# A change to a kernel

A Trainium2 kernel in Tile for eight cores. Each change is traced through the code before it is run; then its result is given, and at the end why.

## The inputs

From the reference program:

~~~python
kernel_name = 'mk_seq_postln_d1_jaxref_r8_1cb8d7'
~~~

The reference program's inputs, by name, type and shape, before any split over the cores:

~~~text
L0_attn_hidden_states: bfloat16 [4, 256, 256]
L0_attn_ln_w: bfloat16 [256]
L0_attn_ln_b: bfloat16 [256]
L0_attn_W_in: bfloat16 [256, 1288]
L0_attn_dt_bias: bfloat16 [8]
L0_attn_A_log: bfloat16 [8]
L0_attn_D: bfloat16 [8]
L0_attn_norm_w: bfloat16 [512]
L0_attn_W_out: bfloat16 [512, 256]
L0_attn_fc1_w: bfloat16 [256, 1024]
L0_attn_fc1_b: bfloat16 [1024]
L0_attn_fc2_w: bfloat16 [1024, 256]
L0_attn_fc2_b: bfloat16 [256]
L0_ffn_w_fc: bfloat16 [640, 256]
L0_ffn_w_proj: bfloat16 [256, 640]
~~~

## The kernel

This version passes the check below.

~~~python
import contextlib
import concourse.bass as bass
import concourse.tile as tile
from concourse import mybir
AF = mybir.ActivationFunctionType
OP = mybir.AluOpType
BF = mybir.dt.bfloat16
F32 = mybir.dt.float32
PSUM = bass.MemoryType.PSUM
EPS = 1e-5
def input_shard_spec():
    every = ("core_a", "core_b", "hbm")
    return {
        "L0_attn_hidden_states": (("core_a", "core_b"), None, None),
        "L0_ffn_w_fc": (every, None),
        "L0_ffn_w_proj": (every, None),
    }
def kernel(tc, ins, outs):
    nc = tc.nc
    x_in = ins["L0_attn_hidden_states"].ap()
    out = outs[0]
    V, S, G, T, Y = nc.vector, nc.scalar, nc.gpsimd, nc.tensor, nc.sync
    with contextlib.ExitStack() as st:
        sb = st.enter_context(tc.sbuf_pool(name="sb", bufs=1))
        ps = st.enter_context(tc.tile_pool(name="ps", bufs=1, space=PSUM))
        st.enter_context(tc.manual_schedule())
        def sbt(shape, dt, name):
            return sb.tile(shape, dt, name=name)
        def bank(n, name, dt=F32):
            return ps.tile([128, 512 if dt == F32 else 1024], dt, name=name, tag=f"b{n}")
        def mm(o, l, r, start=False, stop=False):
            T.matmul(o, l, r, start=start, stop=stop, skip_group_check=True)
        x2 = sbt([128, 2, 256], BF, "x2")
        W = sbt([128, 2, 776], BF, "W")
        Wz = sbt([128, 2, 512], BF, "Wz")
        F1 = sbt([128, 2, 1024], BF, "F1")
        Wo = sbt([128, 4, 256], BF, "Wo")
        F2 = sbt([128, 8, 256], BF, "F2")
        wfs = sbt([80, 256], BF, "wfs")
        wps = sbt([32, 640], BF, "wps")
        rows = sbt([128, 16], BF, "rows")
        lw = sbt([128, 128], BF, "lw")
        rowb = sbt([128, 8], BF, "rowb")
        lwb = sbt([128, 128], BF, "lwb")
        lwc = sbt([128, 128], BF, "lwc")
        rowd = sbt([128, 256], BF, "rowd")
        w_in = ins["L0_attn_W_in"].ap().rearrange("(c p) n -> p c n", p=128)
        asum = sbt([128, 2], F32, "asum")
        asums = sbt([128, 8, 2], F32, "asums")
        qloc = sbt([128, 320], BF, "qloc")
        qf = sbt([128, 2, 8, 80], BF, "qf")
        qp = sbt([128, 8, 160], BF, "qp")
        every = sbt([128, 8, 256], BF, "every")
        V.memset(lw[:], 0.0)
        V.memset(rows[:], 0.0)
        V.memset(lwb[:], 0.0)
        V.memset(rowb[:], 0.0)
        V.memset(lwc[:], 0.0)
        V.memset(rowd[:], 0.0)
        Y.dma_start(out=x2[:], in_=x_in[0].rearrange("(h p) f -> p h f", p=128))
        S.dma_start(out=lw[0:2, :], in_=ins["L0_attn_ln_w"].ap().rearrange("(k p) -> k p", p=128))
        S.dma_start(out=lw[2:4, :], in_=ins["L0_attn_ln_b"].ap().rearrange("(k p) -> k p", p=128))
        S.preload_act_table_set("natural_log_exp_and_others")
        Y.dma_start(out=wfs[:], in_=ins["L0_ffn_w_fc"].ap())
        Y.dma_start(out=wps[:], in_=ins["L0_ffn_w_proj"].ap())
        Y.dma_start(out=W[:], in_=w_in[:, :, 512:1288])
        Y.dma_start(out=Wz[:], in_=w_in[:, :, 0:512])
        Y.dma_start(out=F1[:], in_=ins["L0_attn_fc1_w"].ap().rearrange("(c p) n -> p c n", p=128))
        Y.dma_start(out=Wo[:], in_=ins["L0_attn_W_out"].ap().rearrange("(c p) n -> p c n", p=128))
        Y.dma_start(out=F2[:], in_=ins["L0_attn_fc2_w"].ap().rearrange("(c p) n -> p c n", p=128))
        onesb = sbt([128, 128], BF, "onesb")
        G.memset(onesb[:], 1.0)
        ident = sbt([128, 128], BF, "ident")
        G.affine_select(ident[:], onesb[:], pattern=[[-1, 128]], compare_op=OP.is_equal, fill=0.0,
                        base=0, channel_multiplier=1)
        G.dma_start(out=rows[0:1, 0:8], in_=ins["L0_attn_A_log"].ap().unsqueeze(0))
        G.dma_start(out=rows[0:1, 8:16], in_=ins["L0_attn_dt_bias"].ap().unsqueeze(0))
        tri = sbt([128, 128], BF, "tri")
        G.affine_select(tri[:], onesb[:], pattern=[[1, 128]], compare_op=OP.is_ge, fill=0.0,
                        base=0, channel_multiplier=-1)
        G.dma_start(out=rowb[0:1, 0:8], in_=ins["L0_attn_D"].ap().unsqueeze(0))
        G.dma_start(out=rowd[0:1, :], in_=ins["L0_attn_fc2_b"].ap().unsqueeze(0))
        G.dma_start(out=lwc[0:8, :], in_=ins["L0_attn_fc1_b"].ap().rearrange("(k p) -> k p", p=128))
        G.dma_start(out=lwb[0:4, :], in_=ins["L0_attn_norm_w"].ap().rearrange("(c p) -> c p", p=128))
        half_g = G.partition_id() % 2
        cc = st.enter_context(tc.collective(replica_groups=[list(range(8))], sems=7,
                                            shared_outs=[asums[:], qf[:], qp[:], every[:]]))
        xown = sbt([128, 256], BF, "xown")
        G.tensor_copy(xown[:], x2[:, bass.ds(half_g, 1), :].rearrange("p a f -> p (a f)"))
        epst = sbt([128, 1], F32, "epst")
        V.memset(epst[:], EPS)
        tab = sbt([128, 2], F32, "tab")
        V.memset(tab[:, 0:1], 0.0)
        V.memset(tab[:, 1:2], 1.0)
        mhalf = sbt([128, 1], F32, "mhalf")
        V.memset(mhalf[:], -0.5)
        onesf = sbt([128, 128], F32, "onesf")
        V.memset(onesf[:], 1.0)
        half_v = V.partition_id() % 2
        ident2 = sbt([128, 128], BF, "ident2")
        V.tensor_scalar(ident2[:], ident[:], 2.0, None, op0=OP.mult)
        maskn = sbt([128, 128], BF, "maskn")
        V.tensor_scalar(maskn[:], tri[:], 1.0, 30000.0, op0=OP.subtract, op1=OP.mult)
        stri = sbt([128, 128], BF, "stri")
        V.tensor_tensor(stri[:], onesb[:], tri[:], op=OP.subtract)
        sel0 = ident[:, 0:1].to_broadcast([128, 128])
        mask4 = maskn[:].unsqueeze(1).to_broadcast([128, 4, 128])
        sm = bank(0, "sm")
        seg = [bank(1 + g, f"seg{g}") for g in range(2)]
        pt = [bank(4, "ptp", BF), bank(3, "pto", BF)]
        wt = bank(5, "wt", BF)
        wb = bank(7, "wb")
        pm = bank(6, "pm")
        pA = pm[:, 256:264]
        def warm(n, b):
            for _ in range(n):
                mm(b[:], ident[:], onesb[:].unsqueeze(1).to_broadcast([128, 4, 128]), start=True, stop=True)
        warm(5, wb)
        mm(pA, sel0, rows[:, 0:8], start=True, stop=True)
        for g in range(2):
            mm(seg[g][:], ident[:], mask4, start=True)
        for c in range(2):
            T.transpose(wt[:, c * 80:(c + 1) * 80], wfs[:, c * 128:(c + 1) * 128], ident[0:80, 0:80])
        mm(sm[:, 112:116], lw[:], ident[:, 0:4], start=True, stop=True)
        for c in range(5):
            T.transpose(wt[:, 160 + c * 32:192 + c * 32], wps[:, c * 128:(c + 1) * 128], ident[0:32, 0:32])
        st6 = sbt([128, 2, 6], F32, "st6")
        mv1 = sbt([128, 2, 2], F32, "mv1")
        for t in range(2):
            V.bn_stats(st6[:, t, :], x2[:, t, :])
        for t in range(2):
            V.bn_aggr(mv1[:, t, :], st6[:, t, :])
        rs1 = sbt([128, 2], F32, "rs1")
        Aneg = sbt([128, 8], F32, "Aneg")
        S.activation(rs1[:], mv1[:, :, 1], AF.Ln, bias=epst[:])
        S.activation(rs1[:], rs1[:], AF.Exp, scale=-0.5)
        S.activation(Aneg[:], pA, AF.Exp)
        S.preload_act_table_set("softplus")
        wT = sbt([128, 320], BF, "wT")
        xn = sbt([128, 2, 256], BF, "xn")
        for t in range(2):
            V.tensor_scalar(xn[:, t, :], x2[:, t, :], mv1[:, t, 0:1], rs1[:, t:t + 1], op0=OP.subtract, op1=OP.mult)
        lnf = sbt([128, 4], F32, "lnf")
        V.tensor_copy(lnf[:], sm[:, 112:116])
        V.tensor_copy(wT[:], wt[:, 0:320])
        pd = bank(5, "pd")
        for t in range(2):
            for c in range(2):
                T.transpose(pt[1][:, (t * 2 + c) * 128:(t * 2 + c + 1) * 128], xn[:, t, c * 128:(c + 1) * 128], ident[:])
        for c in range(2):
            T.transpose(pt[0][:, c * 128:(c + 1) * 128], xn[:, 0, c * 128:(c + 1) * 128], ident[:])
        mm(pd[:, 0:16], sel0, rows[:, 8:16].unsqueeze(1).to_broadcast([128, 2, 8]), start=True)
        warm(2, wb)
        hso = sbt([128, 2, 128], BF, "hso")
        hsp = sbt([128, 2, 128], BF, "hsp")
        for c in range(2):
            V.tensor_scalar(hso[:, c, :], pt[1][:, bass.ds(half_v * 256 + c * 128, 128)], lnf[:, c:c + 1], lnf[:, 2 + c:3 + c],
                            op0=OP.mult, op1=OP.add)
            S.activation(hsp[:, c, :], pt[0][:, c * 128:(c + 1) * 128], AF.Identity,
                         bias=lnf[:, 2 + c:3 + c], scale=lnf[:, c:c + 1])
        V.tensor_scalar(Aneg[:], Aneg[:], -1.0, None, op0=OP.mult)
        halfm = sbt([128, 1], F32, "halfm")
        V.tensor_copy(halfm[:], tab[:, bass.ds(half_v, 1)])
        V.tensor_reduce(asum[:], wT[:].rearrange("p (w n) -> p w n", w=2), mybir.AxisListType.X, OP.add,
                        apply_absolute_value=True)
        Wc = sbt([128, 2, 4, 2, 64], BF, "Wc")
        for c in range(2):
            G.tensor_copy(Wc[:, c].rearrange("p k g n -> p g k n"),
                          W[:, c, 256:768].rearrange("p (g k n) -> p g k n", g=2, k=4))
        pxb = bank(4, "pxb")
        for t in (0, 1):
            for c in range(2):
                mm(pd[:, t * 8:t * 8 + 8], (hso, hsp)[t][:, c, :], W[:, c, 768:776], stop=(t == 1 and c == 1))
                if t == 1 and c == 0:
                    mm(pm[:, 0:256], ident2[:], xown[:], start=True)
        for c in range(2):
            mm(pxb[:, 256:384], hso[:, c, :], W[:, c, 0:128], start=(c == 0))
        for c in range(2):
            mm(pxb[:, 384:512], W[:, c, 128:256], hso[:, c, :])
        for c in range(2):
            mm(pxb[:, 0:256], hsp[:, c, :], W[:, c, 0:256], stop=(c == 1))
        mm(sm[:, 96:98], onesf[:], asum[:], start=True, stop=True)
        pc = bank(7, "pc")
        for k in range(4):
            for c in range(2):
                mm(pc[:, k * 128:(k + 1) * 128], Wc[:, c, k].rearrange("p g n -> p (g n)"), hso[:, c, :],
                   start=(k == 0 and c == 0), stop=(k == 3 and c == 1))
        dt = sbt([128, 16], F32, "dt")
        S.activation(dt[:], pd[:, 0:16], AF.Softplus)
        S.preload_act_table_set("exp_and_others")
        dtA = sbt([128, 2, 8], BF, "dtA")
        V.tensor_tensor(dtA[:], dt[:].rearrange("p (t h) -> p t h", t=2),
                        Aneg[:].unsqueeze(1).to_broadcast([128, 2, 8]), op=OP.mult)
        mm(sm[:, 48:56], sel0, rowb[:], start=True, stop=True)
        dtAn = sbt([128, 8], BF, "dtAn")
        V.tensor_scalar(dtAn[:], dtA[:, 0, :], -1.0, None, op0=OP.mult)
        mm(sm[:, 72:80], stri[:], dtA[:, 1, :], start=True, stop=True)
        xbs = sbt([128, 512], BF, "xbs")
        V.tensor_copy(xbs[:, 256:512], pxb[:, 256:512])
        ew = sbt([128, 8], F32, "ew")
        Db = sbt([128, 8], F32, "Db")
        xo = xbs[:, 256:384].rearrange("p (g q) -> p g q", g=2)
        xp = xbs[:, 0:128].rearrange("p (g q) -> p g q", g=2)
        CT = sbt([128, 4, 128], BF, "CT")
        V.tensor_copy(CT[:], pc[:].rearrange("p (k i) -> p k i", k=4))
        V.tensor_copy(xbs[:, 0:256], pxb[:, 0:256])
        S.activation(ew[:], sm[:, 72:80], AF.Exp)
        wp = sbt([128, 8], F32, "wp")
        V.scalar_tensor_tensor(wp[:], dt[:, 8:16], halfm[:], ew[:], op0=OP.mult, op1=OP.mult)
        asl = sbt([128, 2], F32, "asl")
        V.tensor_copy(asl[:], sm[:, 96:98])
        for g in range(2):
            for k in range(4):
                h = g * 4 + k
                mm(seg[g][:, k * 128:(k + 1) * 128], dtA[:, 0, h:h + 1].to_broadcast([128, 128]), tri[:])
            mm(seg[g][:], tri[:], dtAn[:, g * 4:g * 4 + 4].unsqueeze(2).to_broadcast([128, 4, 128]), stop=True)
        def headmul(eng, dst, src, sc):
            eng.tensor_tensor(dst, src.unsqueeze(2).to_broadcast([128, 2, 4, 64]),
                              sc.rearrange("p (g k) -> p g k", g=2).unsqueeze(3).to_broadcast([128, 2, 4, 64]),
                              op=OP.mult)
        th = sbt([128, 512], BF, "th")
        xdt = sbt([128, 2, 4, 64], BF, "xdt")
        headmul(G, xdt[:], xo, dt[:, 0:8])
        xw = sbt([128, 2, 4, 64], BF, "xw")
        headmul(G, xw[:], xp, wp[:])
        pg = [bank(3, "pg0"), bank(5, "pg1")]
        L = [sbt([128, 512], BF, f"L{g}") for g in range(2)]
        M = [sbt([128, 512], BF, f"M{g}") for g in range(2)]
        for g in range(2):
            mm(pg[g][:], xbs[g * 64:(g + 1) * 64, 384:512], CT[g * 64:(g + 1) * 64, :, :], start=True, stop=True)
            S.activation(L[g][:], seg[g][:], AF.Exp)
        S.activation(Db[:], sm[:, 48:56], AF.Copy)
        V.tensor_tensor(M[0][:], pg[0][:], L[0][:], op=OP.mult)
        V.tensor_tensor(M[1][:], pg[1][:], L[1][:], op=OP.mult)
        inc = cc.remote_dma_broadcast_einops(asums[:], asl[:], remote_sem=cc.sems[0], repeat="R p f -> S p R f")
        cc.wait_inc(cc.sems[0], inc, acquire=[asums[:]])
        pE = bank(7, "pE")
        for k in range(4):
            for g in range(2):
                h = g * 4 + k
                mm(pE[g * 64:(g + 1) * 64, k * 128:(k + 1) * 128], dtA[:, 0, h:h + 1].to_broadcast([128, 64]), tri[:],
                   start=(k == 0), stop=(k == 3))
        Dx = sbt([128, 2, 4, 64], BF, "Dx")
        headmul(G, Dx[:], xo, Db[:])
        E = sbt([128, 4, 128], BF, "E")
        S.activation(E[:], pE[:].rearrange("p (k i) -> p k i", k=4), AF.Exp)
        Ce = sbt([128, 4, 128], BF, "Ce")
        V.tensor_tensor(Ce[:], CT[:], E[:], op=OP.mult)
        S.preload_act_table_set("gelu_apprx_tanh_and_others")
        pz = bank(4, "pz")
        h1 = sbt([128, 8, 128], BF, "h1")
        ph = [bank(1, "ph0"), bank(2, "ph1")]
        def fc1(n):
            b, k = n // 4, n % 4
            for c in range(2):
                mm(ph[b][:, k * 128:(k + 1) * 128], F1[:, c, n * 128:(n + 1) * 128], hso[:, c, :],
                   start=(n == 0 and c == 0), stop=(k == 3 and c == 1))
        for n in range(4):
            fc1(n)
        for m in range(4):
            for c in range(2):
                mm(pz[:, m * 128:(m + 1) * 128], Wz[:, c, m * 128:(m + 1) * 128], hso[:, c, :],
                   start=(m == 0 and c == 0), stop=(m == 3 and c == 1))
        S.activation(th[:], pz[:], AF.Tanh, scale=0.5)
        pS = bank(7, "pS")
        for g in range(2):
            mm(pS[g * 64:(g + 1) * 64, 0:256], xbs[:, 128 + g * 64:192 + g * 64], xw[:, g].rearrange("p k q -> p (k q)"),
               start=True, stop=True)
        nb = sbt([128, 8], F32, "nb")
        mm(sm[:, 60:64], lwc[:], ident[:, 0:4], start=True)
        mm(sm[:, 56:60], lwb[:], ident[:, 0:4], stop=True)
        S.activation(nb[:], sm[:, 56:64], AF.Copy)
        for n in range(4):
            S.activation(h1[:, n, :], ph[0][:, n * 128:(n + 1) * 128], AF.Gelu_apprx_tanh, bias=nb[:, 4 + n:5 + n])
        Sp = sbt([128, 4, 64], BF, "Sp")
        V.tensor_copy(Sp[:], pS[:, 0:256].rearrange("p (k q) -> p k q", k=4))
        asr = sbt([128, 2], F32, "asr")
        V.tensor_reduce(asr[:], asums[:].rearrange("p r w -> p w r"), mybir.AxisListType.X, OP.add)
        zs = sbt([128, 512], BF, "zs")
        V.scalar_tensor_tensor(zs[:], th[:], 1.0, pz[:], op0=OP.add, op1=OP.mult)
        py = [bank(3, "py0"), bank(5, "py1")]
        def yt(g, k):
            return py[g][(k % 2) * 64:(k % 2 + 1) * 64, (k // 2) * 128:(k // 2 + 1) * 128]
        for g in range(2):
            for k in range(4):
                mm(yt(g, k), xdt[:, g, k, :], M[g][:, k * 128:(k + 1) * 128], start=(k < 2))
        mm(ph[1][:], lwc[:], ident[:, 4:8].unsqueeze(2).to_broadcast([128, 4, 128]), start=True)
        fc1(4)
        fc1(5)
        for g in range(2):
            for m in range(2):
                mm(py[g][:, m * 128:(m + 1) * 128], Dx[:, g, 2 * m:2 * m + 2, :].rearrange("p k q -> p (k q)"), ident[:])
        for g in range(2):
            gs = slice(g * 64, (g + 1) * 64)
            for k in range(4):
                mm(yt(g, k), Sp[gs, k, :], Ce[gs, k, :], stop=(k >= 2))
        fc1(6)
        fc1(7)
        S.activation(h1[:, 4:8, :], ph[1][:].rearrange("p (k i) -> p k i", k=4), AF.Gelu_apprx_tanh)
        N = 640 * 256
        thr = sbt([128, 4], F32, "thr")
        V.tensor_scalar(thr[:, 0:2], asr[:], 0.7 / N, 0.7e-5, op0=OP.mult, op1=OP.max)
        V.tensor_scalar(thr[:, 2:4], asr[:], -0.7 / N, -0.7e-5, op0=OP.mult, op1=OP.min)
        am = sbt([128, 2], F32, "am")
        ffs = sbt([128, 1], F32, "ffs")
        V.tensor_scalar(am[:], asr[:], 1.0 / N, 1e-5, op0=OP.mult, op1=OP.max)
        yg = sbt([128, 4, 128], BF, "yg")
        y2 = sbt([128, 4, 128], BF, "y2")
        sq = sbt([128, 256], BF, "sq")
        sst = sbt([128, 1], F32, "sst")
        for g in range(2):
            V.tensor_tensor(yg[:, 2 * g:2 * g + 2, :], py[g][:, 0:256].rearrange("p (m i) -> p m i", m=2),
                            zs[:, g * 256:(g + 1) * 256].rearrange("p (m i) -> p m i", m=2), op=OP.mult)
        for g in range(2):
            V.tensor_tensor(y2[:, 2 * g:2 * g + 2, :], yg[:, 2 * g:2 * g + 2, :], yg[:, 2 * g:2 * g + 2, :], op=OP.mult)
        for n in range(4):
            mm(pm[:, 0:256], h1[:, n, :], F2[:, n, :])
        mm(pm[:, 0:256], sel0, rowd[:])
        pq = bank(7, "pq")
        for n in range(4, 8):
            mm(pm[:, 0:256], h1[:, n, :], F2[:, n, :], stop=(n == 7))
            if n == 4:
                for c in range(4):
                    mm(pq[:, 0:1], y2[:, c, :], onesb[:, 0:1], start=(c == 0), stop=(c == 3))
        gt = sbt([128, 320], BF, "gt")
        lt = sbt([128, 320], BF, "lt")
        def ternary(w):
            ws = slice(w * 160, (w + 1) * 160)
            V.tensor_scalar(gt[:, ws], wT[:, ws], thr[:, w:w + 1], None, op0=OP.is_gt)
            V.tensor_scalar(lt[:, ws], wT[:, ws], thr[:, 2 + w:3 + w], None, op0=OP.is_lt)
            V.tensor_tensor(qloc[:, ws], gt[:, ws], lt[:, ws], op=OP.subtract)
        ternary(0)
        V.tensor_scalar(sst[:], pq[:, 0:1], 2048 * EPS, None, op0=OP.add)
        ternary(1)
        rms = sbt([128, 1], F32, "rms")
        for c in range(4):
            G.tensor_scalar(Wo[:, c, :], Wo[:, c, :], nb[:, c:c + 1], 512.0 ** 0.5, op0=OP.mult, op1=OP.mult)
        G.tensor_tensor(rms[:], sst[:], mhalf[:], op=OP.pow)
        inc = cc.remote_dma_broadcast_einops(qf[:], qloc[:, 0:160].rearrange("p (c f) -> p c f", c=2),
                                             remote_sem=cc.sems[1], repeat="R p c f -> S p c R f")
        cc.wait_inc(cc.sems[1], inc, acquire=[qf[:]])
        pmsb = sbt([128, 256], F32, "pmsb")
        S.activation(pmsb[:], pm[:, 0:256], AF.Copy)
        pa = bank(4, "pa")
        for c in range(4):
            mm(pa[:, 0:256], yg[:, c, :], Wo[:, c, :], start=(c == 0), stop=(c == 3))
        wb2 = bank(3, "wb2")
        warm(3, wb2)
        v = sbt([128, 256], F32, "v")
        vs = sbt([128, 1], F32, "vs")
        V.scalar_tensor_tensor(v[:], pa[:, 0:256], rms[:], pmsb[:], op0=OP.mult, op1=OP.add, accum_out=vs[:])
        vc = sbt([128, 256], BF, "vc")
        V.tensor_scalar(vc[:], v[:], 256.0, vs[:], op0=OP.mult, op1=OP.subtract)
        inc = cc.remote_dma_broadcast_einops(qp[:], qloc[:, 160:320], remote_sem=cc.sems[2], repeat="R p f -> S p R f")
        cc.wait_inc(cc.sems[2], inc, acquire=[qp[:]])
        G.tensor_scalar(ffs[:], am[:, 0:1], am[:, 0:1], 2.0 ** -16, op0=OP.mult, op1=OP.mult)
        G.tensor_tensor(ffs[:], ffs[:], am[:, 1:2], op=OP.mult)
        vm = sbt([128, 1], F32, "vm")
        G.tensor_scalar(vm[:], vs[:], -1.0 / 256, None, op0=OP.mult)
        px = bank(1, "px", BF)
        for c in range(2):
            T.transpose(px[:, c * 128:(c + 1) * 128], vc[:, c * 128:(c + 1) * 128], ident[:])
        vcT = sbt([128, 2, 128], BF, "vcT")
        V.tensor_copy(vcT[:], px[:, 0:256].rearrange("p (c i) -> p c i", c=2))
        ss2 = sbt([128, 1], F32, "ss2")
        rs2 = sbt([128, 1], F32, "rs2")
        S.activation(sq[:, 0:256], v[:], AF.Square, scale=-256.0, bias=vs[:], accum_out=ss2[:])
        x1 = sbt([128, 256], F32, "x1")
        fsc = sbt([128, 1], F32, "fsc")
        G.tensor_scalar(ss2[:], ss2[:], 2.0 ** -24, EPS, op0=OP.mult, op1=OP.add)
        G.tensor_tensor(rs2[:], ss2[:], mhalf[:], op=OP.pow)
        G.tensor_scalar(fsc[:], rs2[:], rs2[:], ffs[:], op0=OP.mult, op1=OP.mult)
        G.tensor_scalar(x1[:], v[:], vm[:], rs2[:], op0=OP.add, op1=OP.mult)
        h2 = sbt([128, 5, 128], BF, "h2")
        pf = [bank(2, "pf0"), bank(5, "pf1")]
        for n in range(5):
            b, o = (0, n) if n < 2 else (1, n - 2)
            dst = pf[b][:, o * 128:(o + 1) * 128]
            for c in range(2):
                mm(dst, qf[:, c].rearrange("p r f -> p (r f)")[:, n * 128:(n + 1) * 128], vcT[:, c, :], start=(o == 0 and c == 0),
                   stop=(n in (1, 4) and c == 1))
        warm(3, wb2)
        r2 = sbt([128, 5, 128], BF, "r2")
        S.activation(r2[:, 2:5, :], pf[1][:, 0:384].rearrange("p (a b) -> p a b", a=3), AF.Relu)
        S.preload_act_table_set("natural_log_exp_and_others")
        V.tensor_scalar(r2[:, 0:2, :], pf[0][:, 0:256].rearrange("p (a b) -> p a b", a=2), 0.0, None, op0=OP.max)
        V.tensor_tensor(h2[:, 0:2, :], r2[:, 0:2, :], r2[:, 0:2, :], op=OP.mult)
        V.tensor_tensor(h2[:, 2:5, :], r2[:, 2:5, :], r2[:, 2:5, :], op=OP.mult)
        pz2 = bank(7, "pz2")
        for n in range(5):
            mm(pz2[:, 0:256], h2[:, n, :], qp[:, :, n * 32:(n + 1) * 32], start=(n == 0), stop=(n == 4))
        v2 = sbt([128, 256], F32, "v2")
        V.scalar_tensor_tensor(v2[:], pz2[:, 0:256], fsc[:], x1[:], op0=OP.mult, op1=OP.add)
        st3 = sbt([128, 6], F32, "st3")
        V.bn_stats(st3[:], v2[:])
        mv3 = sbt([128, 2], F32, "mv3")
        V.bn_aggr(mv3[:], st3[:])
        rs3 = sbt([128, 1], F32, "rs3")
        S.activation(rs3[:], mv3[:, 1:2], AF.Ln, bias=epst[:])
        S.activation(rs3[:], rs3[:], AF.Exp, scale=-0.5)
        mine = sbt([128, 256], BF, "mine")
        V.tensor_scalar(mine[:], v2[:], mv3[:, 0:1], rs3[:], op0=OP.subtract, op1=OP.mult)
        outp = out.rearrange("b (h p) f -> p (b h) f", p=128)
        Y.dma_start(out=outp[:, 0, :], in_=mine[:])
        incs = []
        for p in range(4):
            rs = slice(p * 32, (p + 1) * 32)
            incs.append(cc.remote_dma_broadcast_einops(every[rs], mine[rs, :], remote_sem=cc.sems[3 + p],
                                                       repeat="R p f -> S p R f"))
        for p in range(4):
            rs = slice(p * 32, (p + 1) * 32)
            cc.wait_inc(cc.sems[3 + p], incs[p], acquire=[every[rs]])
            (S, Y)[p % 2].dma_start(out=outp[rs, 1:8, :], in_=every[rs, 1:8, :])
~~~

## The check

Each version is built for the chip and then run in the instruction-level simulator with its race detector on. The run must end, and the outputs must be finite and agree with the reference within bounds. A version can fail by a data race, a semaphore race, a deadlock, NaN or inf, wrong values, a read of memory that it has not written, or a refusal by the build. The simulator fills memory that was never written with NaN and refuses most reads of bytes that still belong to an earlier tile. Tile gives a tile its slot at its first write; tiles of one tag take their slots in the order in which the code first writes them, while other ready work may be reordered; a deadlock over slots is found when the kernel is built.

## Change 1, to the kernel above

~~~diff
--- before.py
+++ after.py
@@ -223,27 +223,27 @@
         headmul(G, xdt[:], xo, dt[:, 0:8])
         xw = sbt([128, 2, 4, 64], BF, "xw")
         headmul(G, xw[:], xp, wp[:])
-        pg = [bank(3, "pg0"), bank(5, "pg1")]
-        L = [sbt([128, 512], BF, f"L{g}") for g in range(2)]
-        M = [sbt([128, 512], BF, f"M{g}") for g in range(2)]
-        for g in range(2):
-            mm(pg[g][:], xbs[g * 64:(g + 1) * 64, 384:512], CT[g * 64:(g + 1) * 64, :, :], start=True, stop=True)
-            S.activation(L[g][:], seg[g][:], AF.Exp)
-        S.activation(Db[:], sm[:, 48:56], AF.Copy)
-        V.tensor_tensor(M[0][:], pg[0][:], L[0][:], op=OP.mult)
-        V.tensor_tensor(M[1][:], pg[1][:], L[1][:], op=OP.mult)
-        inc = cc.remote_dma_broadcast_einops(asums[:], asl[:], remote_sem=cc.sems[0], repeat="R p f -> S p R f")
-        cc.wait_inc(cc.sems[0], inc, acquire=[asums[:]])
         pE = bank(7, "pE")
         for k in range(4):
             for g in range(2):
                 h = g * 4 + k
                 mm(pE[g * 64:(g + 1) * 64, k * 128:(k + 1) * 128], dtA[:, 0, h:h + 1].to_broadcast([128, 64]), tri[:],
                    start=(k == 0), stop=(k == 3))
+        pg = [bank(3, "pg0"), bank(5, "pg1")]
+        L = [sbt([128, 512], BF, f"L{g}") for g in range(2)]
+        M = [sbt([128, 512], BF, f"M{g}") for g in range(2)]
+        for g in range(2):
+            mm(pg[g][:], xbs[g * 64:(g + 1) * 64, 384:512], CT[g * 64:(g + 1) * 64, :, :], start=True, stop=True)
+            S.activation(L[g][:], seg[g][:], AF.Exp)
+        E = sbt([128, 4, 128], BF, "E")
+        S.activation(E[:], pE[:].rearrange("p (k i) -> p k i", k=4), AF.Exp)
+        S.activation(Db[:], sm[:, 48:56], AF.Copy)
+        V.tensor_tensor(M[0][:], pg[0][:], L[0][:], op=OP.mult)
+        V.tensor_tensor(M[1][:], pg[1][:], L[1][:], op=OP.mult)
+        inc = cc.remote_dma_broadcast_einops(asums[:], asl[:], remote_sem=cc.sems[0], repeat="R p f -> S p R f")
+        cc.wait_inc(cc.sems[0], inc, acquire=[asums[:]])
         Dx = sbt([128, 2, 4, 64], BF, "Dx")
         headmul(G, Dx[:], xo, Db[:])
-        E = sbt([128, 4, 128], BF, "E")
-        S.activation(E[:], pE[:].rearrange("p (k i) -> p k i", k=4), AF.Exp)
         Ce = sbt([128, 4, 128], BF, "Ce")
         V.tensor_tensor(Ce[:], CT[:], E[:], op=OP.mult)
         S.preload_act_table_set("gelu_apprx_tanh_and_others")
@@ -269,41 +269,49 @@
         nb = sbt([128, 8], F32, "nb")
         mm(sm[:, 60:64], lwc[:], ident[:, 0:4], start=True)
         mm(sm[:, 56:60], lwb[:], ident[:, 0:4], stop=True)
-        S.activation(nb[:], sm[:, 56:64], AF.Copy)
+        V.tensor_copy(nb[:], sm[:, 56:64])
         for n in range(4):
             S.activation(h1[:, n, :], ph[0][:, n * 128:(n + 1) * 128], AF.Gelu_apprx_tanh, bias=nb[:, 4 + n:5 + n])
         Sp = sbt([128, 4, 64], BF, "Sp")
         V.tensor_copy(Sp[:], pS[:, 0:256].rearrange("p (k q) -> p k q", k=4))
         asr = sbt([128, 2], F32, "asr")
         V.tensor_reduce(asr[:], asums[:].rearrange("p r w -> p w r"), mybir.AxisListType.X, OP.add)
-        zs = sbt([128, 512], BF, "zs")
-        V.scalar_tensor_tensor(zs[:], th[:], 1.0, pz[:], op0=OP.add, op1=OP.mult)
-        py = [bank(3, "py0"), bank(5, "py1")]
-        def yt(g, k):
-            return py[g][(k % 2) * 64:(k % 2 + 1) * 64, (k // 2) * 128:(k // 2 + 1) * 128]
-        for g in range(2):
-            for k in range(4):
-                mm(yt(g, k), xdt[:, g, k, :], M[g][:, k * 128:(k + 1) * 128], start=(k < 2))
-        mm(ph[1][:], lwc[:], ident[:, 4:8].unsqueeze(2).to_broadcast([128, 4, 128]), start=True)
-        fc1(4)
-        fc1(5)
-        for g in range(2):
-            for m in range(2):
-                mm(py[g][:, m * 128:(m + 1) * 128], Dx[:, g, 2 * m:2 * m + 2, :].rearrange("p k q -> p (k q)"), ident[:])
-        for g in range(2):
-            gs = slice(g * 64, (g + 1) * 64)
-            for k in range(4):
-                mm(yt(g, k), Sp[gs, k, :], Ce[gs, k, :], stop=(k >= 2))
-        fc1(6)
-        fc1(7)
-        S.activation(h1[:, 4:8, :], ph[1][:].rearrange("p (k i) -> p k i", k=4), AF.Gelu_apprx_tanh)
         N = 640 * 256
         thr = sbt([128, 4], F32, "thr")
         V.tensor_scalar(thr[:, 0:2], asr[:], 0.7 / N, 0.7e-5, op0=OP.mult, op1=OP.max)
         V.tensor_scalar(thr[:, 2:4], asr[:], -0.7 / N, -0.7e-5, op0=OP.mult, op1=OP.min)
         am = sbt([128, 2], F32, "am")
         ffs = sbt([128, 1], F32, "ffs")
-        V.tensor_scalar(am[:], asr[:], 1.0 / N, 1e-5, op0=OP.mult, op1=OP.max)
+        gt = sbt([128, 320], BF, "gt")
+        lt = sbt([128, 320], BF, "lt")
+        ws = [slice(w * 160, (w + 1) * 160) for w in range(2)]
+        def compare(w):
+            V.tensor_scalar(gt[:, ws[w]], wT[:, ws[w]], thr[:, w:w + 1], None, op0=OP.is_gt)
+            V.tensor_scalar(lt[:, ws[w]], wT[:, ws[w]], thr[:, 2 + w:3 + w], None, op0=OP.is_lt)
+        def share(w):
+            V.tensor_tensor(qloc[:, ws[w]], gt[:, ws[w]], lt[:, ws[w]], op=OP.subtract)
+        compare(0)
+        zs = sbt([128, 512], BF, "zs")
+        V.scalar_tensor_tensor(zs[:], th[:], 1.0, pz[:], op0=OP.add, op1=OP.mult)
+        py = [bank(3, "py0"), bank(5, "py1")]
+        def yt(g, k):
+            return py[g][(k % 2) * 64:(k % 2 + 1) * 64, (k // 2) * 128:(k // 2 + 1) * 128]
+        for g in range(2):
+            for k in range(4):
+                mm(yt(g, k), xdt[:, g, k, :], M[g][:, k * 128:(k + 1) * 128], start=(k < 2))
+        for g in range(2):
+            for m in range(2):
+                mm(py[g][:, m * 128:(m + 1) * 128], Dx[:, g, 2 * m:2 * m + 2, :].rearrange("p k q -> p (k q)"), ident[:])
+        for g in range(2):
+            gs = slice(g * 64, (g + 1) * 64)
+            for k in range(4):
+                mm(yt(g, k), Sp[gs, k, :], Ce[gs, k, :], stop=(k >= 2))
+        mm(ph[1][:], lwc[:], ident[:, 4:8].unsqueeze(2).to_broadcast([128, 4, 128]), start=True)
+        fc1(4)
+        fc1(5)
+        fc1(6)
+        fc1(7)
+        S.activation(h1[:, 4:8, :], ph[1][:].rearrange("p (k i) -> p k i", k=4), AF.Gelu_apprx_tanh)
         yg = sbt([128, 4, 128], BF, "yg")
         y2 = sbt([128, 4, 128], BF, "y2")
         sq = sbt([128, 256], BF, "sq")
@@ -311,39 +319,38 @@
         for g in range(2):
             V.tensor_tensor(yg[:, 2 * g:2 * g + 2, :], py[g][:, 0:256].rearrange("p (m i) -> p m i", m=2),
                             zs[:, g * 256:(g + 1) * 256].rearrange("p (m i) -> p m i", m=2), op=OP.mult)
+        share(0)
         for g in range(2):
             V.tensor_tensor(y2[:, 2 * g:2 * g + 2, :], yg[:, 2 * g:2 * g + 2, :], yg[:, 2 * g:2 * g + 2, :], op=OP.mult)
         for n in range(4):
             mm(pm[:, 0:256], h1[:, n, :], F2[:, n, :])
         mm(pm[:, 0:256], sel0, rowd[:])
+        pa = bank(4, "pa")
         pq = bank(7, "pq")
+        def out_proj(c):
+            mm(pa[:, 0:256], yg[:, c, :], Wo[:, c, :], start=(c == 0), stop=(c == 3))
+        for c in range(4):
+            G.tensor_scalar(Wo[:, c, :], Wo[:, c, :], nb[:, c:c + 1], 512.0 ** 0.5, op0=OP.mult, op1=OP.mult)
+        out_proj(0)
+        out_proj(1)
         for n in range(4, 8):
             mm(pm[:, 0:256], h1[:, n, :], F2[:, n, :], stop=(n == 7))
             if n == 4:
                 for c in range(4):
                     mm(pq[:, 0:1], y2[:, c, :], onesb[:, 0:1], start=(c == 0), stop=(c == 3))
-        gt = sbt([128, 320], BF, "gt")
-        lt = sbt([128, 320], BF, "lt")
-        def ternary(w):
-            ws = slice(w * 160, (w + 1) * 160)
-            V.tensor_scalar(gt[:, ws], wT[:, ws], thr[:, w:w + 1], None, op0=OP.is_gt)
-            V.tensor_scalar(lt[:, ws], wT[:, ws], thr[:, 2 + w:3 + w], None, op0=OP.is_lt)
-            V.tensor_tensor(qloc[:, ws], gt[:, ws], lt[:, ws], op=OP.subtract)
-        ternary(0)
-        V.tensor_scalar(sst[:], pq[:, 0:1], 2048 * EPS, None, op0=OP.add)
-        ternary(1)
-        rms = sbt([128, 1], F32, "rms")
-        for c in range(4):
-            G.tensor_scalar(Wo[:, c, :], Wo[:, c, :], nb[:, c:c + 1], 512.0 ** 0.5, op0=OP.mult, op1=OP.mult)
-        G.tensor_tensor(rms[:], sst[:], mhalf[:], op=OP.pow)
+        out_proj(2)
+        out_proj(3)
         inc = cc.remote_dma_broadcast_einops(qf[:], qloc[:, 0:160].rearrange("p (c f) -> p c f", c=2),
                                              remote_sem=cc.sems[1], repeat="R p c f -> S p c R f")
         cc.wait_inc(cc.sems[1], inc, acquire=[qf[:]])
+        V.tensor_scalar(sst[:], pq[:, 0:1], 2048 * EPS, None, op0=OP.add)
+        V.tensor_scalar(am[:], asr[:], 1.0 / N, 1e-5, op0=OP.mult, op1=OP.max)
+        compare(1)
+        share(1)
+        rms = sbt([128, 1], F32, "rms")
+        G.tensor_tensor(rms[:], sst[:], mhalf[:], op=OP.pow)
         pmsb = sbt([128, 256], F32, "pmsb")
         S.activation(pmsb[:], pm[:, 0:256], AF.Copy)
-        pa = bank(4, "pa")
-        for c in range(4):
-            mm(pa[:, 0:256], yg[:, c, :], Wo[:, c, :], start=(c == 0), stop=(c == 3))
         wb2 = bank(3, "wb2")
         warm(3, wb2)
         v = sbt([128, 256], F32, "v")
~~~

### Trace

1. The diff, hunk by hunk.
- Hunk 1a: the `pE` tile (tag b7) and its eight matmuls move ahead of the `pg` matmuls (tags b3, b5).
- Hunk 1b: `E` and its Exp move ahead of `Db`, the `M` products and the `asums` broadcast on `cc.sems[0]`.
- Hunk 2a: `nb` is copied out of `sm` (b0) by `V.tensor_copy` instead of a ScalarE Copy.
- Hunk 2b: `thr`, `gt`, `lt` move up; `ternary` splits into `compare` and `share`; `compare(0)` precedes `zs`.
- Hunk 2c: the `ph[1]` bias matmul and `fc1(4..7)` (b2) now follow all `py` matmuls (b3, b5).
- Hunk 3a: `share(0)` sits between `yg` and `y2`; `pa` (b4) and the `Wo` scalings move up; `out_proj` interleaves with the `pm` (b6) group and `pq` (b7).
- Hunk 3b: `sst`, `am`, `compare(1)`, `share(1)` and `rms` follow the `qf` broadcast and its wait on `cc.sems[1]`.

2. Slots for `pE`. Tag b7 is first written in the order wb, pc, pE, pS, pq, pz2, as before. `pE` needs `pc` released, and its only reader is `V.tensor_copy(CT[:], pc...)`. VectorE reaches that after `dtA`, `dtAn` and the copy of `pxb[:, 256:512]`, none of which depends on `pE`. For k=0, g=0 the matmul reads `dtA[:, 0, 0:1]` and `tri`; for k=3, g=1 it reads `dtA[:, 0, 7:8]`; both were written long before. Does putting `pE` before `pg` form a cycle? `pg` needs `CT`, b3 freed by the `hso` reads and b5 freed by Softplus, all earlier. None waits.

3. Flags in `pE`. `start=(k == 0)` is issued once per g, on partitions 0-63 and then 64-127. By the Trainium skill's PSUM page a start clears the whole bank on the quadrants it writes, so the two halves do not clear one another. Columns for k=1..3 then find clear bits and overwrite. The move leaves this order intact.

4. ScalarE order is now L0, L1, E, Db, the gelu preload, Tanh, four gelus, the wide gelu. All Exp calls stay under `exp_and_others`, which is active before `ew`. E waits for `pE`, which TensorE issues before `pg` and which does not wait on ScalarE beyond `dt`. `Db` reads `sm[:, 48:56]`, written by `mm(sm[:, 48:56], sel0, rowb[:])`. `headmul(G, Dx[:], xo, Db[:])` still follows it in code. No circular wait appears.

5. `nb` on VectorE. Its source is fp32 PSUM and its destination fp32 SBUF, which VectorE may read and write. The writers are `mm(sm[:, 60:64], lwc...start=True)` and `mm(sm[:, 56:60], lwb...)`; the first clears bits, the second overwrites columns with clear bits, so columns 56..63 are finite. Could VectorE meet ScalarE in bank 0? ScalarE's last read there is `Db`; the two matmuls come after it in code on the same tile, and `nb` comes after them, so tile dependencies chain the three. The matmuls do not wait on `nb`. The gelus read `nb[:, 4:8]` and GpSimd reads `nb[:, c:c+1]`, both after the write in code.

6. Does VectorE's queue hang with `nb` in it? The order is M0, M1, Ce, nb, Sp, asr. `nb` waits on TensorE past `pS`; `pS` waits on `E` to free b7 and on `xw`, a GpSimd product issued before the first broadcast. `asr` waits on the remote `asums`, whose send needs `asl`, written earlier. Each core sends before it waits, so no core's send depends on a peer's later step. This closes.

7. `compare(0)`: `thr[:, 0:1]` and `thr[:, 2:3]` are written by the two preceding `V.tensor_scalar` lines; `wT[:, 0:160]` was written from `wt`. `gt` and `lt` columns 0..159 are written here and consumed by `share(0)`. For w=1 the slices are 160..319 with `thr[:, 1:2]` and `thr[:, 3:4]`. All four are written, and the arithmetic matches the removed `ternary`.

8. The `py` group: for each g the calls with k=0 and k=1 start on opposite 64-partition halves, and k=2, 3 overwrite columns 128..255. `Dx` matmuls then add on all 128 partitions, and `Sp`/`Ce` add last. Taking out the interleaved `ph[1]` work changes another bank only. `ph[1]`: the bias matmul has `start=True` over 512 columns; `fc1(4)` has start False because n is not 0; `fc1(7)` closes with k=3, c=1. Bias still enters first. b2 was freed by L1.

9. `pa` takes b4 after `pz`, whose readers are Tanh and `zs`; `zs` precedes `yg` on VectorE, and `out_proj(0)` reads `yg`. Are the `Wo` bytes scaled when read? The four GpSimd scalings precede `out_proj(0)` in code and need `nb` only. GpSimd touches SBUF there, so its PSUM ban is not involved. The `pa` start is at c=0, stop at c=3; matmuls between go to banks 6 and 7, so no start clears bank 4.

10. Could TensorE stall on itself at `out_proj(0)`? `yg` needs finished `py` and `zs`; GpSimd reaches the scalings after `Dx` and the `asums` exchange. Neither needs a later TensorE instruction. Then `n == 4` needs the wide gelu, fed by `fc1(7)` issued earlier. `pq` takes b7 after `Sp` is copied.

11. The send of `qf` reads `qloc[:, 0:160]`, completed by `share(0)`. Now `share(1)` writes `qloc` while that send may be in flight. The bytes are columns 160..319, disjoint from those sent, so no read changes. The second send follows `share(1)` in code and reads exactly those columns. Semaphore use is one per exchange, in the old order.

12. `rms` after the `qf` wait: `sst` needs `pq`, which needs no `qf` data, so even a GpSimd queue held by the wait resumes. `am` is written before `ffs` reads it; `rms` is written before `v` reads it. `wb2` takes b3 after `yg` has read `py0`.

13. Weighing: no step yields a fault. The riskiest new access is `share(1)` writing `qloc` beside the outstanding `qf` send, closed by the disjoint slice `ws[1]` of 160..320 against `qloc[:, 0:160]`. Next is `nb` in bank 0, closed by the matmuls between it and `Db`. The forecast is that the version passes.

Verdict before the run: it passes the check (chance of passing: 88 in 100).

### Result

The version passed the check.

## Why change 1 passed

A near version read memory that it had not written, or went out of bounds:

~~~text
concourse.bass_interp.WorkerFailure: Worker process crashed during simulation: 1 (exit code 1), 2 (exit code 1), 3 (exit code 1), 4 (exit code 1), 5 (exit code 1), 6 (exit code 1), 7 (exit code 1), 8 (exit code 1)
Worker 1 raised RuntimeError: Attempt to read data for sbuf tensor nb_354 (id: 68) accessed memory that's uninitialized
(The other workers' errors are in this exception's `raised`, and on stderr.)
~~~

From that version to this one:

~~~diff
--- before.py
+++ after.py
@@ -270,4 +270,5 @@
         mm(sm[:, 60:64], lwc[:], ident[:, 0:4], start=True)
         mm(sm[:, 56:60], lwb[:], ident[:, 0:4], stop=True)
+        V.tensor_copy(nb[:], sm[:, 56:64])
         for n in range(4):
             S.activation(h1[:, n, :], ph[0][:, n * 128:(n + 1) * 128], AF.Gelu_apprx_tanh, bias=nb[:, 4 + n:5 + n])
@@ -282,5 +283,4 @@
         am = sbt([128, 2], F32, "am")
         ffs = sbt([128, 1], F32, "ffs")
-        V.tensor_copy(nb[:], sm[:, 56:64])
         gt = sbt([128, 320], BF, "gt")
         lt = sbt([128, 320], BF, "lt")
~~~

The change could most easily have broken at `nb`, which moves from `S.activation(nb[:], sm[:, 56:64], AF.Copy)` to `V.tensor_copy(nb[:], sm[:, 56:64])`. On ScalarE the copy and the gelus shared a queue. On either engine, the tile dependency orders the write before the gelus' `bias=nb[:, 4 + n:5 + n]`, and Tile takes that dependency from program order. Here the copy stands after the two `sm` matmuls and before the loop of four gelus, so each gelu waits for it.

The near version put the same line after `ffs`, behind the gelus. The first read of `nb` then had no earlier writer, and the later copy could only become a write ordered after a read. The message names `nb_354` as uninitialized. The reader is likely the first gelu, since the message does not name the instruction.

The rule, that a read sees only what the code wrote before it and that most reads of never-written memory are refused, comes from the code's order and the stated check. Legality also holds: the Trainium skill's PSUM page lets VectorE read PSUM, and `nb` is SBUF. GpSimd reads only the SBUF copy when it scales `Wo`.

The other moved writes keep the same property: `share(0)` precedes the `qf` send, and `am` precedes `ffs`. The simulator pass does not settle a chip run (not run).

The trace in hindsight. Step 5 decided it: the gelus and GpSimd read `nb` "both after the write in code", which the near version's failure confirms.
Step 4 is false in "All Exp calls stay under `exp_and_others`": the Exps for `rs1`, `Aneg` and `rs3` follow `natural_log_exp_and_others`; those for `ew`, L0, L1 and E fit the claim.
Step 9 is false in "need `nb` only": the scalings also read `Wo`, loaded by `Y.dma_start`.
Step 12 is false in "a GpSimd queue held by the wait": by default `cc.wait_inc` executes nothing and holds no engine; later accesses to `qf` wait.
Step 13 ranks `share(1)` above `nb`; the near run shows `nb` was the placement that fails.
The result settles the slot and queue doubts of steps 2, 6 and 10 for the build and simulator.

To carry over. When a copy is moved to another engine or to another place in the code, check that it still stands before the first instruction that reads its tile, because Tile makes a reader wait only for writes the code issued earlier.
